# A change to a kernel

A Trainium2 kernel in raw Bass for eight cores. Each change is traced through the code before it is run; then its result is given, and at the end why.

## The inputs

From the reference program:

~~~python
kernel_name = 'mk_conv_seq_d1_conv_nchw256_8d740e'
_drawn_inputs = setup_inputs
def setup_inputs(seed: int = 0):
    np.random.seed(seed)
    _w = jnp.asarray
    def _rec_inputs():
        import jax
        import jax.numpy as jnp
        _gk = jax.random.key(seed)
        x = -0.0002091 + 1 * jax.random.normal(jax.random.fold_in(_gk, 1), (32, 256, 56, 56), jnp.float32)
        return x
    x = _rec_inputs()
    def _L0_conv_setup():
        import jax, jax.numpy as jnp
        import numpy as np
        B, C, H, W = (32, 256, 56, 56)
        WS = 7
        NH = 4
        DH = 64
        CMID = 256
        EPS = 1e-05
        def _depthwise(x, w):
            return jax.lax.conv_general_dilated(x, w, window_strides=(1, 1), padding='SAME', feature_group_count=x.shape[1], dimension_numbers=('NCHW', 'OIHW', 'NCHW'))
        key = jax.random.key(seed)
        ks = jax.random.split(key, 12)
        return {'x': jax.random.normal(ks[0], (B, C, H, W), jnp.float32), 'bn_gamma': jnp.ones((C,), jnp.float32), 'bn_beta': jnp.zeros((C,), jnp.float32), 'bn_mean': jnp.zeros((C,), jnp.float32), 'bn_var': jnp.ones((C,), jnp.float32), 'w_qk': jax.random.normal(ks[1], (2 * C, C), jnp.float32) * 0.05, 'w_v': jax.random.normal(ks[2], (CMID, C), jnp.float32) * 0.05, 'w_conv3': jax.random.normal(ks[3], (CMID, 1, 3, 3), jnp.float32) * 0.1, 'w_conv5': jax.random.normal(ks[4], (CMID, 1, 5, 5), jnp.float32) * 0.1, 'w_conv7': jax.random.normal(ks[5], (CMID, 1, 7, 7), jnp.float32) * 0.1, 'attn_w': jax.random.uniform(ks[6], (1, CMID, 1, 1), jnp.float32), 'c3_w': jax.random.uniform(ks[7], (1, CMID, 1, 1), jnp.float32), 'c5_w': jax.random.uniform(ks[8], (1, CMID, 1, 1), jnp.float32), 'c7_w': jax.random.uniform(ks[9], (1, CMID, 1, 1), jnp.float32), 'w_proj': jax.random.normal(ks[10], (C, CMID), jnp.float32) * 0.05}
    _L0_conv_all = _L0_conv_setup()
    _L0_conv_in = {k: v for k, v in _L0_conv_all.items() if k in ('bn_gamma', 'bn_beta', 'bn_mean', 'bn_var', 'w_qk', 'w_v', 'w_conv3', 'w_conv5', 'w_conv7', 'attn_w', 'c3_w', 'c5_w', 'c7_w', 'w_proj', )}
    del _L0_conv_all
    return {
        "x": x,
        "L0_conv_bn_gamma": _L0_conv_in["bn_gamma"],
        "L0_conv_bn_beta": _L0_conv_in["bn_beta"],
        "L0_conv_bn_mean": _L0_conv_in["bn_mean"],
        "L0_conv_bn_var": _L0_conv_in["bn_var"],
        "L0_conv_w_qk": _L0_conv_in["w_qk"],
        "L0_conv_w_v": _L0_conv_in["w_v"],
        "L0_conv_w_conv3": _L0_conv_in["w_conv3"],
        "L0_conv_w_conv5": _L0_conv_in["w_conv5"],
        "L0_conv_w_conv7": _L0_conv_in["w_conv7"],
        "L0_conv_attn_w": _L0_conv_in["attn_w"],
        "L0_conv_c3_w": _L0_conv_in["c3_w"],
        "L0_conv_c5_w": _L0_conv_in["c5_w"],
        "L0_conv_c7_w": _L0_conv_in["c7_w"],
        "L0_conv_w_proj": _L0_conv_in["w_proj"],
    }
def setup_inputs(seed=0):
    import zlib
    import numpy as np
    out = dict(_drawn_inputs(seed))
    spreads = {'L0_conv_bn_gamma': (1.0, 0.2),
     'L0_conv_bn_beta': (0.0, 0.1),
     'L0_conv_bn_mean': (0.0, 0.1),
     'L0_conv_bn_var': (1.0, 0.2)}
    factors = {}
    for name, (base, spread) in spreads.items():
        noise = np.random.default_rng([zlib.crc32(name.encode()), seed]).standard_normal(out[name].shape)
        drawn = base * np.exp(spread * noise) if base else spread * noise
        out[name] = jnp.asarray(drawn.astype(out[name].dtype))
    for name, factor in factors.items():
        out[name] = (out[name] * factor).astype(out[name].dtype)
    return out
~~~

## The kernel

This version passes the check below. Parts that the changes do not touch are left out, as marked.

~~~python
from contextlib import ExitStack
import concourse.bass as bass
from concourse import mybir
ALU = mybir.AluOpType
ACT = mybir.ActivationFunctionType
F32 = mybir.dt.float32
F16 = mybir.dt.float16
AX_X = mybir.AxisListType.X
NCORES = 8
P = 128
WS = 7
T = WS * WS
DH = 64
EPS = 1e-5
def window_attention_block(nc, x, w_qk_t, w_v_t, w_proj_t, bn, attn_w, conv7, conv5, conv3, conv_w, out):
    B, C, HW = x.shape
    H = W = 56
    N1, N2 = H // WS, W // WS
    KC = C // P
    ROW = N2 * T
    PAD = ROW + DH - T
    PAIRS = N2 // 2
    CP = P
    T2 = 2 * T
    BANK = 512
    WB = BANK // P
    NW = N1 * N2
    CB = BANK // NW
    CSTEPS = CP // (2 * CB)
    YW = 4
    SCALE = float(DH) ** -0.5
    G2 = 13
    UP = 64.0
# ... lines 34 to 39 stand in the diff
    with ctx:
        def sb(name, shape, dt=F32):
            return ctx.enter_context(nc.sbuf_tensor(name, shape, dt))
        def sem(name):
            return ctx.enter_context(nc.semaphore(name))
# ... lines 45 to 51 stand in the diff
        xf = sb("xf", [P, KC, ROW])
        xn = sb("xn", [P, 2, 2, KC, N2, DH], F16)
        q = sb("q", [P, 2, KC, PAD], F16)
        k = sb("k", [P, 2, KC, ROW], F16)
        kd_flat = sb("kd", [P, 2 * KC * 2 * ROW], F16)
        vc = sb("vc", [P, NW * CP])
        O = sb("O", [P, 2, N1, ROW])
# ... lines 59 to 65 stand in the diff
        rs = sb("rs", [P, 2, N2])
        wqk = sb("wqk", [P, 2, KC, 2 * C], F16)
        wv = sb("wv", [P, 2, KC, 2, CP], F16)
        wp = sb("wp", [P, 2, 2, C], F16)
        ident = sb("ident", [P, P])
        zero = sb("zero", [P, 1])
        bnp = sb("bnp", [P, 4, KC])
        bna = sb("bna", [P, 5, KC])
# ... lines 74 to 84 stand in the diff
        weff_flat = xc_flat[0:T, NS:NS + NF].rearrange("p (u c) -> p u c", u=2)
        weff = xc_flat[0:T, NS:NS + NF].rearrange("p (u o e d) -> p u o e d", u=2, o=KC, e=2)
        stage, used = O[:].rearrange("p e r t -> p (e r t)"), [0]
        def staged(n, parts=P):
            used[0] += n
            return stage[0:parts, used[0] - n:used[0]]
        NQ, NV = KC * 2 * C, KC * 2 * CP
        w_in = staged(NQ + NV + 2 * C)
        w7 = staged(KC * T).rearrange("p (o a b) -> p o a b", a=WS, b=WS)
        w5 = staged(KC * 25).rearrange("p (o a b) -> p o a b", a=5, b=5)
        w3 = staged(KC * 9).rearrange("p (o a b) -> p o a b", a=3, b=3)
        shift_f32 = staged(WS * G2 * WS, T).rearrange("p (c a b) -> p c a b", a=G2, b=WS)
        bn_loaded = sem("bn_loaded")
        loads = sem("const_loads")
        wqk_loaded = sem("wqk_loaded")
        wv_loaded = sem("wv_loaded")
        wp_loaded = sem("wp_loaded")
        pads_zero = sem("pads_zero")
        pool_chain = sem("pool_chain")
        ident_ready = sem("ident_ready")
        shift_drawn = sem("shift_drawn")
        shift_ready = sem("shift_ready")
        chain = sem("dve_chain")
        var_ready = sem("var_ready")
        aw_ready = sem("aw_ready")
        root_ready = sem("root_ready")
        bn_ready = sem("bn_ready")
        weff_ready = sem("weff_ready")
        taps_zero = sem("taps_cleared")
        weff_t_done = sem("weff_transposed")
        weff_hi = sem("weff_hi")
        weff_lo = sem("weff_lo")
        taps_done = sem("taps_in_psum")
        taps_hi = sem("taps_hi")
        taps_lo = sem("taps_lo")
        wqk_hi = sem("wqk_hi")
        wqk_lo = sem("wqk_lo")
        weights_hi = sem("weights_hi")
# ... lines 123 to 125 left out
        x_loaded = sem("x_loaded")
        stored = sem("stored")
        xf_ready = sem("xf_ready")
# ... lines 129 to 132 left out
        qk_lo = sem("qk_lo")
# ... lines 134 to 136 left out
        v_lo = sem("v_lo")
        s_done = sem("s_done")
        max_ready = sem("max_ready")
        s_read = sem("s_read")
        exp_ready = sem("exp_ready")
        sum_ready = sem("sum_ready")
        rec_ready = sem("rec_ready")
        p_ready = sem("p_ready")
# ... lines 145 to 151 stand in the diff
        conv_read = sem("conv_read")
        conv_read_b = sem("conv_second_read")
        ct_done = sem("ct_done")
        xcs_ready = sem("xcs_ready")
# ... lines 156 to 159 left out
        res_done = sem("res_done")
        R1, R2, R4 = N1, 2 * N1, 4 * N1
# ... lines 162 to 166 left out
        x_v = x.rearrange("b (k p) n -> b p k n", p=P)
        out_v = out.rearrange("b (k p) n -> b p k n", p=P)
        def rows_of(t, lo, hi):
            return t.rearrange("p (a i w) -> p a i w", a=WS, i=N1)[:, :, lo:hi]
        PIECES = 8
        def piece(t, c):
            n = HW * KC // PIECES
            kc, at = divmod(c * n, HW)
# ... lines 175 to 178 left out
        def tokens(t):
            return t.rearrange("p (j t) -> p j t", t=T)
        Pw = Pn[:, :, :, :, 0:T].rearrange("p (b r) o e k -> p b (r o e) k", b=2)
        S = ps[:, SB:SB + 2, 0:ROW].rearrange("p b (g k) -> p b g k", k=T)
        vq = vc[:].bitcast(F16).rearrange("p (u x c y) -> p u x c y", u=2, x=NW // YW, y=YW)
        conv = vc[0:T2].rearrange("p (h x c y) -> p h x c y", h=2, x=NW // YW, y=YW // 2)
        tap_cols = taps[:, 0:2 * CP * T2].rearrange("p (u c k) -> p u c k", u=2, c=CP)
        taps_f32 = taps[:].bitcast(F32)
        TAP_WORDS = (2 * CP * T2 + P - T2) // 2
# ... lines 188 to 194 stand in the diff
            n = slice((1 - half) * C, (2 - half) * C)
            return wqk[:, u, :, n], w_in[:, 0:NQ].rearrange("p (k n) -> p k n", k=KC)[:, :, n]
        def window(n):
# ... lines 198 to 205 stand in the diff
            return vq[:, u, x, ob * DH:(ob + 1) * DH, y]
        def pt_source(b):
            return ps[:, OB + b].rearrange("p (g q) -> p g q", q=DH)[:, :, 0:T]
        def conv_part(s, b):
            cps = slice((2 * s + b) * CB, (2 * s + b + 1) * CB)
            return conv[:, :, :, cps], ps[0:T2, CONVB[s] + b].rearrange("p (n h x y) -> p h x n y", n=CB, h=2, y=YW // 2)
# ... lines 212 to 224 stand in the diff
        def _(sp):
            def load(n, pieces):
                for c in pieces:
                    sp.dma_start(piece(xb[:, n % 2], c), piece(x_v[n], c)).then_inc(x_loaded, 16)
            def store(n, pieces):
                for c in pieces:
                    sp.dma_start(piece(out_v[n], c), piece(xb[:, n % 2], c)).then_inc(stored, 16)
            sp.dma_start(bnp[:], bn).then_inc(bn_loaded, 16)
# ... lines 233 to 273 stand in the diff
                    sp.wait_ge(res_done, B * R2 + 2 * (hi - 1) + kc + 1)
                    sp.dma_start(rows_of(out_v[last][:, kc], lo, hi),
                                 rows_of(xb[:, last % 2, kc], lo, hi)).then_inc(stored, 16)
            sp.wait_ge(stored, (last * PIECES + KC * (len(cuts) - 1)) * 16)
        @block.gpsimd
        def _(pool):
            nc.gpsimd.memset(zero[:], 0.0).then_inc(pads_zero, 1)
            nc.gpsimd.memset(ident[:], 0.0).then_inc(pool_chain, 1)
            nc.gpsimd.memset(ones[:], 1.0).then_inc(pool_chain, 1)
            nc.gpsimd.memset(shift_f32, 0.0).then_inc(pool_chain, 1)
            pool.wait_ge(pool_chain, 3)
            nc.gpsimd.affine_select(out=ident[:], in_=ident[:], compare_op=ALU.not_equal, fill=1.0, base=0,
                                    pattern=[[-1, P]], channel_multiplier=1).then_inc(ident_ready, 1)
            nc.gpsimd.memset(xn[:].rearrange("p u b k j t -> p (u b k j) t")[:, :, T:], 0.0).then_inc(pads_zero, 1)
            nc.gpsimd.memset(q[:].rearrange("p u o t -> p (u o) t")[:, :, ROW:], 0.0).then_inc(pads_zero, 1)
            nc.gpsimd.memset(kd_flat[:].bitcast(F32), 0.0).then_inc(pads_zero, 1)
            nc.gpsimd.memset(Pn[:].rearrange("p r o e k -> p (r o e) k")[:, :, T:], 0.0).then_inc(pads_zero, 1)
# ... lines 291 to 302 left out
            def split_xn(i, r):
                if r >= 2:
                    pool.wait_ge(v_done, i * R2 + 2 * (r - 1))
                    pool.wait_ge(qk_done, i * R4 + 4 * (r - 1))
                pool.wait_ge(xf_ready, KC * (i * R1 + r + 1))
                whole = xf[:].rearrange("p k (j t) -> p k j t", t=T)
                high, low = (xn[:, u, r % 2, :, :, 0:T] for u in range(2))
                nc.gpsimd.tensor_tensor(high, whole, ones[:].unsqueeze(2).unsqueeze(3).broadcast_to([P, KC, N2, T]),
                                        ALU.mult).then_inc(xn_hi, 1)
                pool.wait_ge(xn_hi, i * R1 + r)
                nc.gpsimd.tensor_tensor(low, whole, high, ALU.subtract).then_inc(xn_lo, 1)
            def normalise_p(i, r):
                for b in range(2):
                    pool.wait_ge(rec_ready, i * R2 + 2 * r + b + 1)
                    nc.gpsimd.tensor_tensor(Pw[:, b], Pw[:, b], rs[:, b].unsqueeze(2).broadcast_to([P, N2, T]),
                                            ALU.mult).then_inc(p_ready, 1)
            def xc_low(i, r):
                for b in range(2 if r < xc_pool(i) else 1):
                    t = slice(b * WB * T, (b + 1) * WB * T)
                    pool.wait_ge(xc_hi, i * R2 + 2 * r + b + 1)
# ... lines 323 to 329 stand in the diff
                ahead = i + 1 < B
                for r in range(1, N1):
                    normalise_p(i, r)
                    if ahead or r + 2 < N1:
# ... lines 334 to 336 left out
                if ahead:
                    normalise_p(i, N1)
                    split_xn(i, N1 + 2)
        @block.tensor
# ... lines 341 to 348 stand in the diff
                pe.wait_ge(shift_ready, 1)
                pe.wait_ge(weff_lo, 1)
# ... lines 351 to 363 stand in the diff
                m.then_inc(taps_done, 1)
# ... lines 365 to 376 stand in the diff
            def project_v(i, r, b):
# ... lines 378 to 398 stand in the diff
                b, s = p // 2, (p % 2 * KC + ob) * T2
                if r and g % N2 == 0:
                    pe.wait_ge(s_read, i * R2 + 2 * (r - 1) + b + 1)
                for n, (u, v) in enumerate(PASSES):
# ... lines 403 to 406 left out
            def all_scores(i, r):
                scores_start(i, r)
                for g in range(2 * N2):
                    scores(i, r, g)
# ... lines 411 to 419 stand in the diff
                        for ob in range(KC):
                            s = ((p % 2) * KC + ob) * P
                            m = nc.tensor.transpose(ps[:, OB + b, s:s + P],
# ... lines 423 to 436 stand in the diff
                if s == 0 and b == 0:
                    pe.wait_ge(v_lo, (i + 1) * R2)
                before = max((n for n in range(s) if CONVB[n] == first), default=None)
                if before is not None:
# ... lines 441 to 448 stand in the diff
                    cp = (2 * s + b) * CB + n8
                    for n, (u, v) in enumerate(PASSES):
                        at = (u * CP + cp) * T2
                        to = ps[:, first + b, n8 * NW:(n8 + 1) * NW].rearrange("p (h x y) -> p x h y", h=2, y=YW // 2)
# ... lines 453 to 455 left out
            def convolve(i, steps):
                for s in steps:
                    for b in range(2):
                        convolve_bank(i, s, b)
            def transpose_conv(i, r):
                if r == 0:
                    pe.wait_ge(conv_read, (i + 1) * CSTEPS)
                    pe.wait_ge(conv_read_b, (i + 1) * CSTEPS)
# ... lines 464 to 471 left out
            def project_out(i, r):
# ... lines 473 to 478 left out
                for ob in range(KC):
                    if r:
                        pe.wait_ge(res_done, (i + 1) * R2 + 2 * (r - 1) + ob + 1)
                    elif i + 1 < B:
                        pe.wait_ge(v_lo, (i + 1) * R2 + ob + 1)
# ... lines 484 to 489 left out
            pe.wait_ge(ident_ready, 1)
            pe.wait_ge(bn_ready, 1)
            for _ in range(WARM_UP):
                nc.tensor.transpose(ps[:, OB, 0:P], ident[:], ident[:])
            pe.wait_ge(pads_zero, 5)
            for half in range(2):
# ... lines 496 to 532 stand in the diff
                if ahead:
                    project_v(i, N1, 1)
                transpose_conv(i, 1)
                if ahead:
# ... lines 537 to 542 left out
                            scores(i, N1, g)
                    project_out(i, r)
        @block.scalar
        def _(act):
# ... lines 547 to 552 stand in the diff
            def normalise(i, r, halves=range(KC)):
                image = i + r // N1
                if image == 0 and r == 0:
                    act.wait_ge(x_first, 16 * KC)
                elif image == 0 and r == 1:
                    act.wait_ge(x_second, 16 * KC)
                elif image == 0 and r == 4:
                    act.wait_ge(x_loaded, 16 * KC)
                elif r == N1:
                    act.wait_ge(x_loaded, (KC + image * PIECES) * 16)
                if r:
                    act.wait_ge(xn_lo, i * R1 + r)
                for kc in halves:
                    nc.scalar.activation(
                        xf[:, kc].rearrange("p (j a b) -> p j a b", a=WS, b=WS),
                        pixels(xb[:, image % 2, kc], r % N1), ACT.Identity,
                        bias=bna[:, 3, kc:kc + 1], scale=bna[:, 2, kc:kc + 1]).then_inc(xf_ready, 1)
            def qk_high(i, r, groups):
                if r and 0 in groups:
                    act.wait_ge(s_done, i * R2 + 2 * r)
                for g in groups:
                    act.wait_ge(qk_done, i * R4 + 4 * r + g + 1)
                    nc.scalar.mul(*qk_parts(0, g), 1.0 / UP).then_inc(qk_hi, 1)
            def v_high(i, r, banks=range(2)):
                for b in banks:
                    if r == N1 and b == 0:
                        act.wait_ge(ct_done, i * R2 + 2)
                    act.wait_ge(v_done, i * R2 + 2 * r + b + 1)
                    for dst, src in v_parts(0, r, b):
                        m = nc.scalar.mul(dst, src, 1.0 / UP)
                    m.then_inc(v_hi, 1)
            def exponentials(i, r, halves=range(2)):
                for b in halves:
                    act.wait_ge(s_read, i * R2 + 2 * r + b + 1)
                    nc.scalar.activation(Pw[:, b], Pw[:, b], ACT.Exp, scale=SCALE).then_inc(exp_ready, 1)
            def pt_high(i, r, banks):
                for b in banks:
                    act.wait_ge(pt_done, i * R2 + 2 * r + b + 1)
# ... lines 591 to 602 stand in the diff
                act.wait_ge(conv_done, i * C2 + 2 * s + 1)
                nc.scalar.mul(*conv_part(s, 0), 1.0 / (UP * UP_OUT)).then_inc(conv_read, 1)
            def xc_high(i, r):
                if r >= 2:
                    act.wait_ge(proj_done, i * R2 + 2 * (r - 1))
                for b in range(2):
                    act.wait_ge(xcs_ready, i * R2 + 2 * r + b + 1)
                    t = slice(b * WB * T, (b + 1) * WB * T)
# ... lines 611 to 620 stand in the diff
                nc.scalar.mul(*wqk_half(half, 0), UP).then_inc(wqk_hi, 1)
            act.wait_ge(wv_loaded, 16)
            nc.scalar.mul(wv[:, 0].rearrange("p k e n -> p (k e n)"), w_in[:, NQ:NQ + NV], UP).then_inc(weights_hi, 1)
            act.wait_ge(pads_zero, 5)
# ... lines 625 to 666 stand in the diff
                for s in range(2, CSTEPS):
                    read_conv(i, s)
                if ahead:
                    v_high(i, N1, (0,))
# ... lines 671 to 680 left out
        def _(dve):
            steps = [0]
            def then(ins):
                steps[0] += 1
                ins.then_inc(chain, 1)
                dve.wait_ge(chain, steps[0])
# ... lines 687 to 702 left out
            def low(dst, whole, scale, high):
                return nc.vector.scalar_tensor_tensor(out=dst, in0=whole, scalar=scale, in1=high, op0=ALU.mult,
                                                      op1=ALU.subtract)
            def weights_low(n):
                w, cols, up = ((wv, slice(NQ, NQ + NV), UP), (wp, slice(NQ + NV, NQ + NV + 2 * C), UP_OUT))[n]
                dve.wait_ge(weights_hi, n + 1)
                names = "abc"[:len(w.shape) - 2]
                flat = f"p {' '.join(names)} -> p ({' '.join(names)})"
                low(w[:, 1].rearrange(flat), w_in[:, cols], up, w[:, 0].rearrange(flat)).then_inc(weights_lo, 1)
            whole = xf[:].rearrange("p k (j t) -> p k j t", t=T)
# ... lines 713 to 719 stand in the diff
                dve.wait_ge(wqk_hi, half + 1)
                high, w = wqk_half(half, 0)
                low(wqk_half(half, 1)[0], w, UP, high).then_inc(wqk_lo, 1)
            nc.vector.memset(sm[:], 0.0).then_inc(res_done, R2)
            def qk_low(i, r, groups):
                for g in groups:
                    dve.wait_ge(qk_hi, i * R4 + 4 * r + g + 1)
                    low(*qk_parts(1, g), 1.0 / UP, qk_parts(0, g)[0]).then_inc(qk_lo, 1)
            def v_low(i, r, banks=range(2)):
                for b in banks:
                    dve.wait_ge(v_hi, i * R2 + 2 * r + b + 1)
                    for (dst, src), (high, _) in zip(v_parts(1, r, b), v_parts(0, r, b)):
                        m = low(dst, src, 1.0 / UP, high)
                    m.then_inc(v_lo, 1)
# ... lines 734 to 753 left out
            def read_conv(i, s):
# ... lines 755 to 757 left out
                dst, src = conv_part(s, 1)
                nc.vector.tensor_scalar(dst, src, 1.0 / (UP * UP_OUT), None, ALU.mult).then_inc(conv_read_b, 1)
            def combine(i, r):
                if r == 0:
                    dve.wait_ge(o_read, (i + 1) * R2)
                for b in range(2):
                    dve.wait_ge(ct_done, i * R2 + 2 * r + b + 1)
                    t = slice(b * WB * T, (b + 1) * WB * T)
                    o = O[:, :, r, t].rearrange("p e (j q) -> p e j q", q=T)
                    nc.vector.tensor_tensor(
                        o, ps[:, CTB[r % 2] + b, 0:WB * T2].rearrange("p (j e q) -> p e j q", j=WB, e=2), o,
                        ALU.add).then_inc(xcs_ready, 1)
            def xc_low(i, r):
                t = slice(WB * T, 2 * WB * T)
                dve.wait_ge(xc_hi, i * R2 + 2 * r + 2)
                nc.vector.tensor_tensor(xc[:, 1, r % 2, :, t], O[:, :, r, t], xc[:, 0, r % 2, :, t],
                                        ALU.subtract).then_inc(xc_lo_b, 1)
            def residual(i, r):
                for ob in range(KC):
                    dve.wait_ge(proj_done, i * R2 + 2 * r + ob + 1)
                    px = pixels(xb[:, i % 2, ob], r)
# ... lines 779 to 794 stand in the diff
                    mid = w7[:, ob, o:o + m, o:o + m]
# ... lines 796 to 837 stand in the diff
                combine(i, 0)
                if ahead:
                    v_low(i, N1, (0,))
                if xc_pool(i) == 0:
# ... lines 842 to 855 left out
def kernel(x, L0_conv_bn_gamma, L0_conv_bn_beta, L0_conv_bn_mean, L0_conv_bn_var, L0_conv_w_qk, L0_conv_w_v,
# ... lines 857 to 862 left out
    B, C, H, W = x.shape
    KC = C // P
# ... lines 865 to 893 left out
~~~

## The check

Each version is built for the chip and then run in the instruction-level simulator with its race detector on. The run must end, and the outputs must be finite and agree with the reference within bounds. A version can fail by a data race, a semaphore race, a deadlock, NaN or inf, wrong values, a read of memory that it has not written, or a refusal by the build. The simulator fills memory that was never written with NaN and refuses most reads of bytes that still belong to an earlier tile. The race detector takes semaphore waits and drains, with what follows from them, as order. Queue order serves between TensorE's matmuls and transposes, except in the row-tile case below; on another engine it does not order a compute instruction's write after an earlier compute instruction's read, whatever the distance. It also counts as data races, when nothing orders them, two engines on one PSUM bank and 32-partition quadrant, reads included; two matmuls from different row tiles of one tiling mode into one bank and quadrant; and two Pool instructions in which different Q7 cores both read or both write the same 16 partitions, the cores being counted from each operand's start partition. A wait on an engine's compute instruction covers its earlier compute instructions. Most reads of SBUF or PSUM bytes last written under another tensor's name are refused, padding included.

## Change 1, to the kernel above

~~~diff
--- before.py
+++ after.py
@@ -34,6 +34,7 @@
     UP_OUT = 8.0
     PASSES = ((0, 0), (0, 1), (1, 0))
     NP = len(PASSES)
+    QUARTERS = ((0, 0), (1, 1), (0, 1), (1, 0))
     TAP_GROUPS = -(-T // WB)
     WARM_UP = 15
     ctx = ExitStack()
@@ -45,7 +46,7 @@
         ps = ctx.enter_context(nc.psum_tensor("ps", [P, 8, BANK], F32))
         QKB, VB, SB, OB = 0, 2, 4, 6
         QK_ORDER = (2, 3, 0, 1)
-        CONVB = (VB, SB, QKB, VB, SB, OB, SB, QKB)
+        CONVB = (QKB, SB, VB, QKB, SB, VB, OB, SB)
         CTB = (OB, QKB)
         LAST_V = max(n for n, bank in enumerate(CONVB) if bank == VB)
         xb = sb("xb", [P, 2, KC, HW])
@@ -59,7 +60,6 @@
         taps = sb("taps", [P, 2 * CP * T2 + P - T2], F16)
         Pn = sb("Pn", [P, PAIRS, KC, 2, DH])
         pt = sb("pt", [P, 2, 2, ROW], F16)
-        PT_flat = sb("PT", [P, 2 * 2 * 2 * ROW], F16)
         xc_flat = sb("xc", [P, 2 * 2 * 2 * ROW], F16)
         mx = sb("mx", [P, 2, N2])
         sm = sb("sm", [P, 2, N2])
@@ -74,11 +74,10 @@
         consts = sb("consts", [P, 2, KC])
         aw = sb("aw", [P, 2])
         ones = sb("ones", [P, 1])
+        warm = sb("warm", [P, 1])
         cw = sb("cw", [P, 3, KC])
         kd = kd_flat[:].rearrange("p (u o e w t) -> p u o e w t", u=2, o=KC, e=2, t=T)
         kd_rows = kd_flat[:].rearrange("p (u o e t) -> p u o e t", u=2, o=KC, e=2)
-        PT = PT_flat[:].rearrange("p (u e r o w q) -> p u e r o w q", u=2, e=2, r=PAIRS, o=KC, w=2)
-        PT_rows = PT_flat[:].rearrange("p (u e b q) -> p u e b q", u=2, e=2, b=2)
         xc = xc_flat[:].rearrange("p (u r e t) -> p u r e t", u=2, r=2, e=2)
         NS, NF = WS * G2 * WS, 2 * C
         shift = xc_flat[0:T, 0:NS].rearrange("p (c a b) -> p c a b", a=G2, b=WS)
@@ -145,7 +144,6 @@
         pt_done = sem("pt_done")
         pt_hi = sem("pt_hi")
         pt_lo = sem("pt_lo")
-        p_spread = sem("p_spread")
         pv_done = sem("pv_done")
         o_read = sem("o_read")
         conv_done = sem("conv_done")
@@ -188,7 +186,7 @@
         DVE_CLEARS, ACT_CLEARS = TAP_WORDS // 8, TAP_WORDS // 8
         CLEAR = TAP_WORDS // 16
         def qk_parts(u, g):
-            src = ps[:, QKB + g % 2, 0:ROW]
+            src = ps[:, (QKB, QKB + 1, VB, VB + 1)[g], 0:ROW]
             h = QK_ORDER[g]
             return (q[:, u, h, 0:ROW] if h < KC else k[:, u, h - KC]), src
         def wqk_half(half, u):
@@ -198,8 +196,9 @@
             return divmod(n, YW)
         def v_parts(u, r, b):
             x0 = (r % N1 * N2 + b * WB) // YW
+            bank = (VB if r == N1 else QKB) + b
             return [(vq[:, u, x0 + x],
-                     ps[:, VB + b, x * YW * CP:(x + 1) * YW * CP].rearrange("p (y c) -> p c y", y=YW))
+                     ps[:, bank, x * YW * CP:(x + 1) * YW * CP].rearrange("p (y c) -> p c y", y=YW))
                     for x in range(WB // YW)]
         def v_head(u, n, ob):
             x, y = window(n)
@@ -212,13 +211,12 @@
         def tap_part(g, u, e):
             n = min(WB, T - g * WB)
             return (tap_cols[DH * e:DH * e + T, u, :, T * e + g * WB:T * e + g * WB + n],
-                    ps[DH * e:DH * e + T, OB + u, 0:n * P].rearrange("p (k c) -> p c k", k=n))
-        TAPS_BY_ROW = (0, 0, 1, 3, 5, 7, 9, 11, TAP_GROUPS)
-        def v_leads(i, r):
-            return i == 0 or r != 1
+                    ps[DH * e:DH * e + T, SB + u, 0:n * P].rearrange("p (k c) -> p c k", k=n))
+        TAPS_BY_ROW = (0, 0, 0, 3, 5, 7, 9, 11, TAP_GROUPS)
         SCORES_BY_ROW = (0, 8, 12)
         SHIFT_ROWS, SUM_ROWS = (2, 3), (5, 6)
-        CONV_BEFORE = 3
+        CONV_BEFORE, CONV_BEFORE_LAST = 2, 3
+        LOADS_BY_ROW = {3: range(0, 3), 4: range(3, 6), 5: range(6, PIECES)}
         TAPS_IN_ROW = [range(*TAPS_BY_ROW[r:r + 2]) for r in range(N1)]
         block = ctx.enter_context(nc.Block())
         @block.sync
@@ -233,41 +231,33 @@
             for kc in range(KC):
                 sp.dma_start(rows_of(xb[:, 0, kc], 0, 1), rows_of(x_v[0][:, kc], 0, 1)).then_inc(x_first, 16)
             sp.dma_start(w_in[:, 0:NQ], w_qk_t).then_inc(wqk_loaded, 16)
-            for dst, src in ((w7, conv7), (w5, conv5), (w3, conv3), (cw[:], conv_w), (aw[:], attn_w)):
-                sp.dma_start(dst, src).then_inc(loads, 16)
             sp.dma_start(w_in[:, NQ:NQ + NV], w_v_t).then_inc(wv_loaded, 16)
             for kc in range(KC):
                 sp.dma_start(rows_of(xb[:, 0, kc], 1, 4), rows_of(x_v[0][:, kc], 1, 4)).then_inc(x_second, 16)
+            for dst, src in ((w7, conv7), (w5, conv5), (w3, conv3), (cw[:], conv_w), (aw[:], attn_w)):
+                sp.dma_start(dst, src).then_inc(loads, 16)
             sp.dma_start(w_in[:, NQ + NV:], w_proj_t).then_inc(wp_loaded, 16)
+            for kc in range(KC):
+                sp.dma_start(rows_of(xb[:, 0, kc], 4, N1), rows_of(x_v[0][:, kc], 4, N1)).then_inc(x_loaded, 16)
             def spread_k(i, r):
                 sp.wait_ge(qk_lo, i * R4 + 4 * r + KC)
                 for e in range(2):
                     p = slice(DH * e, DH * (e + 1))
                     sp.dma_start(kd_rows[p, :, :, e], k[p]).then_inc(k_spread, 16)
-            def spread_p(i, r):
-                if i == 0 and r == 0:
-                    sp.wait_ge(pads_zero, 6)
-                sp.wait_ge(pt_lo, i * R2 + 2 * (r + 1))
-                for e in range(2):
-                    p = slice(DH * e, DH * (e + 1))
-                    sp.dma_start(PT_rows[p, :, e], pt[p]).then_inc(p_spread, 16)
             spread_k(0, 0)
-            for kc in range(KC):
-                sp.dma_start(rows_of(xb[:, 0, kc], 4, N1), rows_of(x_v[0][:, kc], 4, N1)).then_inc(x_loaded, 16)
             half = PIECES // 2
             for i in range(B):
                 for r in range(1, N1 + 1):
                     if r < N1 or i + 1 < B:
                         spread_k(i, r)
-                    spread_p(i, r - 1)
                     if i and r <= 2:
                         if r == 1:
                             sp.wait_ge(res_done, (i + 1) * R2)
                         store(i - 1, range((r - 1) * half, r * half))
-                    if i + 1 < B and r in (3, 4):
+                    if i + 1 < B and r in LOADS_BY_ROW:
                         if r == 3:
                             sp.wait_ge(stored, i * PIECES * 16)
-                        load(i + 1, range((r - 3) * half, (r - 2) * half))
+                        load(i + 1, LOADS_BY_ROW[r])
             last, cuts = B - 1, (0, 5, N1)
             for lo, hi in zip(cuts, cuts[1:]):
                 for kc in range(KC):
@@ -323,7 +313,6 @@
                     nc.gpsimd.tensor_tensor(xc[:, 1, r % 2, :, t], O[:, :, r, t], xc[:, 0, r % 2, :, t],
                                             ALU.subtract).then_inc(xc_lo, 1)
             split_xn(0, 1)
-            nc.gpsimd.memset(PT_flat[:].bitcast(F32), 0.0).then_inc(pads_zero, 1)
             split_xn(0, 2)
             normalise_p(0, 0)
             for i in range(B):
@@ -341,8 +330,9 @@
         def _(pe):
             def transpose_weff():
                 pe.wait_ge(weff_ready, 1)
+                pe.wait_ge(s_read, 2)
                 for ob in range(KC):
-                    m = nc.tensor.transpose(ps[0:T, OB, ob * P:(ob + 1) * P],
+                    m = nc.tensor.transpose(ps[0:T, SB, ob * P:(ob + 1) * P],
                                             w7[:, ob].rearrange("p a b -> p (a b)"), ident[:])
                 m.then_inc(weff_t_done, 1)
             def build_taps(r, g):
@@ -351,13 +341,12 @@
                 if g:
                     pe.wait_ge(taps_hi, g)
                     pe.wait_ge(taps_lo, g)
-                if r >= 2:
-                    pe.wait_ge(o_read, 2 * (r - 1))
+                pe.wait_ge(s_read, 2 * r)
                 for k in range(g * WB, min(g * WB + WB, T)):
                     a, b = k // WS, k % WS
                     for u in range(2):
                         for e in range(2):
-                            to = ps[DH * e:DH * e + T, OB + u, (k % WB) * P:(k % WB + 1) * P]
+                            to = ps[DH * e:DH * e + T, SB + u, (k % WB) * P:(k % WB + 1) * P]
                             m = nc.tensor.matmul(to.rearrange("p (o d) -> p o d", d=DH),
                                                  shift[:, b, WS - 1 - a:2 * WS - 1 - a].rearrange("p a b -> p (a b)"),
                                                  weff[:, u, :, e], start=True, stop=True)
@@ -365,12 +354,16 @@
             def project_qk(i, r, groups):
                 pe.wait_ge(xn_lo, i * R1 + r + 1)
                 for g in groups:
-                    if r or g >= 2:
-                        pe.wait_ge(qk_lo, i * R4 + 4 * r + g - 1)
+                    if r and g < 2:
+                        pe.wait_ge(v_lo, i * R2 + 2 * (r - 1) + g + 1)
+                    elif r == 1:
+                        pe.wait_ge(res_done, (i + 1) * R2)
+                    if r and g >= 2:
+                        pe.wait_ge(qk_lo, i * R4 + 4 * (r - 1) + g + 1)
                     h = QK_ORDER[g]
                     for n, (u, v) in enumerate(PASSES):
                         for kc in range(KC):
-                            m = nc.tensor.matmul(tokens(ps[:, QKB + g % 2, 0:ROW]), wqk[:, u, kc, h * P:(h + 1) * P],
+                            m = nc.tensor.matmul(tokens(qk_parts(0, g)[1]), wqk[:, u, kc, h * P:(h + 1) * P],
                                                  xn[:, v, r % 2, kc, :, 0:T], start=(n == 0 and kc == 0),
                                                  stop=(n == NP - 1 and kc == KC - 1))
                     m.then_inc(qk_done, 1)
@@ -378,21 +371,25 @@
                 pe.wait_ge(xn_lo, i * R1 + r + 1)
                 if r == N1:
                     pe.wait_ge((conv_read, conv_read_b)[b], i * CSTEPS + LAST_V + 1)
-                elif r:
-                    pe.wait_ge(v_lo, i * R2 + 2 * (r - 1) + b + 1)
-                    if r == 1:
-                        pe.wait_ge(res_done, (i + 1) * R2)
+                else:
+                    pe.wait_ge(qk_lo, i * R4 + 4 * r + b + 1)
+                bank = (VB if r == N1 else QKB) + b
                 for j in range(b * WB, (b + 1) * WB):
                     for n, (u, v) in enumerate(PASSES):
                         for kc in range(KC):
                             for e in range(2):
-                                m = nc.tensor.matmul(ps[DH * e:DH * (e + 1), VB + b, j % WB * CP:(j % WB + 1) * CP],
+                                m = nc.tensor.matmul(ps[DH * e:DH * (e + 1), bank, j % WB * CP:(j % WB + 1) * CP],
                                                      xn[:, u, r % 2, kc, j], wv[:, v, kc, e],
                                                      start=(n == 0 and kc == 0), stop=(n == NP - 1 and kc == KC - 1))
                 m.then_inc(v_done, 1)
             def scores_start(i, r):
                 pe.wait_ge(qk_lo, i * R4 + 4 * (r + 1))
                 pe.wait_ge(k_spread, (i * R1 + r + 1) * 2 * 16)
+                if i == 0 and r == 1:
+                    pe.wait_ge(weff_lo, 1)
+                if i == 0 and r < N1:
+                    pe.wait_ge(taps_hi, TAPS_BY_ROW[r + 1])
+                    pe.wait_ge(taps_lo, TAPS_BY_ROW[r + 1])
             def scores(i, r, g):
                 p, ob, w = g // 4, g // 2 % 2, g % 2
                 t = (2 * p + w) * T
@@ -411,9 +408,6 @@
             def transpose_p(i, r):
                 if r:
                     pe.wait_ge(o_read, i * R2 + 2 * r)
-                if i == 0:
-                    pe.wait_ge(taps_hi, TAPS_BY_ROW[min(r + 2, N1)])
-                    pe.wait_ge(taps_lo, TAPS_BY_ROW[min(r + 2, N1)])
                 for b in range(2):
                     pe.wait_ge(p_ready, i * R2 + 2 * r + b + 1)
                     for p in range(2 * b, 2 * b + 2):
@@ -423,14 +417,17 @@
                                                     Pn[:, p, ob].rearrange("p e k -> p (e k)"), ident[:])
                     m.then_inc(pt_done, 1)
             def attend(i, r):
-                pe.wait_ge(p_spread, (i * R1 + r + 1) * 2 * 16)
+                pe.wait_ge(pt_lo, i * R2 + 2 * (r + 1))
                 pe.wait_ge(v_lo, i * R2 + 2 * (r + 1))
                 for j in range(N2):
                     for n, (u, v) in enumerate(PASSES):
-                        for ob in range(KC):
-                            to = ps[DH * ob:DH * (ob + 1), OB + j // WB, j % WB * T2:(j % WB + 1) * T2]
-                            m = nc.tensor.matmul(tokens(to), v_head(u, r * N2 + j, ob),
-                                                 PT[:, v, :, j // 2, ob, j % 2], start=(n == 0), stop=(n == NP - 1))
+                        for e, ob in QUARTERS:
+                            rows = slice(DH * e, DH * (e + 1))
+                            at = (j // 2 % 2 * KC + ob) * T2 + j % 2 * T
+                            m = nc.tensor.matmul(ps[DH * ob:DH * (ob + 1), OB + e, j * T:(j + 1) * T],
+                                                 v_head(u, r * N2 + j, ob)[rows],
+                                                 pt[rows, v, j // WB, at:at + T],
+                                                 start=(n == 0), stop=(n == NP - 1))
                 m.then_inc(pv_done, 1)
             def convolve_bank(i, s, b):
                 first = CONVB[s]
@@ -441,8 +438,8 @@
                     pe.wait_ge((conv_read, conv_read_b)[b], i * CSTEPS + before + 1)
                 elif first == SB:
                     pe.wait_ge(s_read, (i + 1) * R2)
-                elif first == QKB and i + 1 < B:
-                    pe.wait_ge(qk_lo, (i + 1) * R4 + 4)
+                elif first in (QKB, VB) and i + 1 < B:
+                    pe.wait_ge(qk_lo, (i + 1) * R4 + 4 * (first == VB) + 2 * (first == QKB))
                 elif first == OB:
                     pe.wait_ge(o_read, (i + 1) * R2)
                 for n8 in range(CB):
@@ -496,37 +493,35 @@
                 pe.wait_ge(wqk_lo, half + 1)
                 project_qk(0, 0, (2 * half, 2 * half + 1))
             pe.wait_ge(weights_lo, 1)
-            for e in range(2):
-                project_v(0, 0, e)
-            transpose_weff()
+            for b in range(2):
+                project_v(0, 0, b)
             all_scores(0, 0)
-            for g in TAPS_IN_ROW[0]:
-                build_taps(0, g)
             for i in range(B):
                 ahead = i + 1 < B
                 for r in range(1, N1 + 1):
                     taps_here = TAPS_IN_ROW[r] if i == 0 and r < N1 else ()
-                    if r < N1 and v_leads(i, r):
-                        project_v(i, r, 0)
-                        for g in taps_here[0:1]:
-                            build_taps(r, g)
-                        project_v(i, r, 1)
-                        for g in taps_here[1:]:
-                            build_taps(r, g)
+                    before = 0 if r < N1 else CONV_BEFORE if ahead else CONV_BEFORE_LAST
                     if r < N1 or ahead:
                         project_qk(i, r, (0, 1))
-                    transpose_p(i, r - 1)
+                    for g in taps_here[0:1]:
+                        build_taps(r, g)
                     if r < N1 or ahead:
                         project_qk(i, r, (2, 3))
-                    if r < N1 and not v_leads(i, r):
+                    else:
+                        convolve(i, range(before))
+                    transpose_p(i, r - 1)
+                    if i == 0 and r == 1:
+                        transpose_weff()
+                    for g in taps_here[1:]:
+                        build_taps(r, g)
+                    if r < N1:
                         for b in range(2):
                             project_v(i, r, b)
-                    if r < N1:
                         all_scores(i, r)
-                    else:
-                        convolve(i, range(CONV_BEFORE))
+                    elif ahead:
+                        convolve(i, range(before))
                     attend(i, r - 1)
-                convolve(i, range(CONV_BEFORE, CSTEPS))
+                convolve(i, range(before, CSTEPS))
                 if ahead:
                     project_v(i, N1, 0)
                 transpose_conv(i, 0)
@@ -547,6 +542,7 @@
             act.wait_ge(var_ready, 1)
             nc.scalar.activation(bna[:, 1], bna[:, 0], ACT.Sqrt).then_inc(root_ready, 1)
             act.wait_ge(pads_zero, 1)
+            nc.scalar.activation(warm[:], zero[:], ACT.Exp)
             nc.scalar.copy(taps_f32[:, DVE_CLEARS:DVE_CLEARS + ACT_CLEARS],
                            zero[:].broadcast_to([P, ACT_CLEARS])).then_inc(taps_zero, 1)
             act.wait_ge(bn_ready, 1)
@@ -591,12 +587,8 @@
                     nc.scalar.copy(tokens(pt[:, 0, b]), pt_source(b)).then_inc(pt_hi, 1)
             def read_o(i, r):
                 act.wait_ge(pv_done, i * R1 + r + 1)
-                if i == 0 and r == 0:
-                    act.wait_ge(aw_ready, 1)
                 for e in range(2):
-                    nc.scalar.mul(O[:, e, r].rearrange("p (b j q) -> p b j q", b=2, j=WB),
-                                  ps[:, OB:OB + 2, 0:WB * T2].rearrange("p b (j e q) -> p e b j q", e=2, q=T)[:, e],
-                                  aw[:, e:e + 1]).then_inc(o_read, 1)
+                    nc.scalar.mul(O[:, e, r], ps[:, OB + e, 0:ROW], aw[:, e:e + 1]).then_inc(o_read, 1)
             def read_conv(i, s):
                 if s == 0:
                     act.wait_ge(pv_done, (i + 1) * R1)
@@ -611,10 +603,9 @@
                     nc.scalar.copy(xc[:, 0, r % 2, :, t], O[:, :, r, t]).then_inc(xc_hi, 1)
             def read_taps(g):
                 act.wait_ge(taps_done, g + 1)
-                for u in range(2 - g % 2):
-                    for e in range(2):
-                        m = nc.scalar.copy(*tap_part(g, u, e))
-                    m.then_inc((taps_hi, taps_lo)[u], 1)
+                for e in range(2):
+                    m = nc.scalar.copy(*tap_part(g, 0, e))
+                m.then_inc(taps_hi, 1)
             normalise(0, 0)
             act.wait_ge(wqk_loaded, 16)
             for half in range(2):
@@ -625,42 +616,40 @@
             qk_high(0, 0, (0, 1))
             normalise(0, 1)
             qk_high(0, 0, (2, 3))
-            act.wait_ge(loads, 16 * 5)
-            nc.scalar.mul(aw[:], aw[:], 1.0 / UP_OUT).then_inc(aw_ready, 1)
-            act.wait_ge(wp_loaded, 16)
-            nc.scalar.mul(wp[:, 0].rearrange("p e n -> p (e n)"), w_in[:, NQ + NV:], UP_OUT).then_inc(weights_hi, 1)
-            for e in range(2):
-                v_high(0, 0, (e,))
-            act.wait_ge(weff_t_done, 1)
-            nc.scalar.mul(weff_flat[:, 0], ps[0:T, OB, 0:C], UP).then_inc(weff_hi, 1)
+            v_high(0, 0)
             normalise(0, 2)
-            act.wait_ge(taps_zero, 3)
-            for g in TAPS_IN_ROW[0]:
-                read_taps(g)
             for i in range(B):
                 ahead = i + 1 < B
                 for r in range(1, N1 + 1):
                     taps_here = TAPS_IN_ROW[r] if i == 0 and r < N1 else ()
                     if i == 0 or r > 1:
                         exponentials(i, r - 1)
+                    if r < N1 or ahead:
+                        qk_high(i, r, (0, 1))
                     if r >= 2:
                         read_o(i, r - 2)
-                    lead = (0, 1) if r < N1 and v_leads(i, r) else ()
-                    v_high(i, r, lead[0:1])
-                    for g in taps_here:
+                    for g in taps_here[0:1]:
                         read_taps(g)
-                    if r < N1 or ahead:
-                        qk_high(i, r, (0,))
-                    v_high(i, r, lead[1:2])
-                    if r < N1 or ahead:
-                        qk_high(i, r, (1,))
-                    pt_high(i, r - 1, (0, 1))
+                    if r < N1 and (ahead or r + 2 < N1):
+                        normalise(i, r + 2, (0,))
                     if r < N1 or ahead:
                         qk_high(i, r, (2, 3))
-                    if r < N1 and not v_leads(i, r):
+                    pt_high(i, r - 1, (0, 1))
+                    if i == 0 and r == 1:
+                        act.wait_ge(weff_t_done, 1)
+                        nc.scalar.mul(weff_flat[:, 0], ps[0:T, SB, 0:C], UP).then_inc(weff_hi, 1)
+                        act.wait_ge(loads, 16 * 5)
+                        nc.scalar.mul(aw[:], aw[:], 1.0 / UP_OUT).then_inc(aw_ready, 1)
+                        act.wait_ge(wp_loaded, 16)
+                        nc.scalar.mul(wp[:, 0].rearrange("p e n -> p (e n)"), w_in[:, NQ + NV:],
+                                      UP_OUT).then_inc(weights_hi, 1)
+                        act.wait_ge(taps_zero, 3)
+                    for g in taps_here[1:]:
+                        read_taps(g)
+                    if r < N1:
                         v_high(i, r)
-                    if r < N1 and (ahead or r + 2 < N1):
-                        normalise(i, r + 2)
+                        if ahead or r + 2 < N1:
+                            normalise(i, r + 2, (1,))
                 for s in (0, 1):
                     read_conv(i, s)
                 read_o(i, N1 - 1)
@@ -713,7 +702,8 @@
             high0, low0 = (xn[:, u, 0, :, :, 0:T] for u in range(2))
             for kc in range(KC):
                 dve.wait_ge(xf_ready, kc + 1)
-                then(nc.vector.tensor_copy(high0[:, kc], whole[:, kc]))
+                then(nc.vector.tensor_tensor(high0[:, kc], whole[:, kc],
+                                             ones[:].unsqueeze(2).broadcast_to([P, N2, T]), ALU.mult))
                 m = nc.vector.tensor_tensor(low0[:, kc], whole[:, kc], high0[:, kc], ALU.subtract)
             m.then_inc(xn_lo, 1)
             for half in range(2):
@@ -779,16 +769,11 @@
                     nc.vector.tensor_tensor(px, ps[:, VB + ob, 0:ROW].rearrange("p (j a b) -> p j a b", a=WS, b=WS),
                                             px, ALU.add).then_inc(res_done, 1)
             def read_taps(g):
-                if g % 2 == 0:
-                    return
                 dve.wait_ge(taps_done, g + 1)
                 for e in range(2):
                     m = nc.vector.tensor_copy(*tap_part(g, 1, e))
                 m.then_inc(taps_lo, 1)
-            weights_low(0)
-            qk_low(0, 0, (0, 1))
-            dve.wait_ge(loads, 16 * 5)
-            for ob in range(KC):
+            def merge_taps(ob):
                 then(nc.vector.tensor_scalar(w7[:, ob], w7[:, ob], cw[:, 0, ob:ob + 1], None, ALU.mult))
                 for n, (w, m) in enumerate(((w5, 5), (w3, 3))):
                     o = (WS - m) // 2
@@ -796,42 +781,40 @@
                     then(nc.vector.scalar_tensor_tensor(out=mid, in0=w[:, ob], scalar=cw[:, n + 1, ob:ob + 1],
                                                         in1=mid, op0=ALU.mult, op1=ALU.add))
                 one = w7[:, ob, WS // 2, WS // 2:WS // 2 + 1]
-                m = nc.vector.tensor_scalar(one, one, 1.0, None, ALU.add)
-                if ob + 1 < KC:
-                    then(m)
-            m.then_inc(weff_ready, 1)
+                return nc.vector.tensor_scalar(one, one, 1.0, None, ALU.add)
+            weights_low(0)
+            qk_low(0, 0, (0, 1))
+            dve.wait_ge(loads, 16 * 5)
+            then(merge_taps(0))
             qk_low(0, 0, (2, 3))
-            dve.wait_ge(shift_drawn, 1)
-            nc.vector.tensor_copy(shift, shift_f32).then_inc(shift_ready, 1)
             v_low(0, 0)
-            dve.wait_ge(weff_hi, 1)
-            low(weff_flat[:, 1], ps[0:T, OB, 0:C], UP, weff_flat[:, 0]).then_inc(weff_lo, 1)
             softmax_shift(0, 0)
-            weights_low(1)
-            dve.wait_ge(taps_zero, 3)
-            for g in TAPS_IN_ROW[0]:
-                read_taps(g)
             for i in range(B):
                 ahead = i + 1 < B
                 for r in range(1, N1 + 1):
                     taps_here = TAPS_IN_ROW[r] if i == 0 and r < N1 else ()
                     if i == 0 or r > 1:
                         softmax_sum(i, r - 1)
-                    lead = (0, 1) if r < N1 and v_leads(i, r) else ()
-                    v_low(i, r, lead[0:1])
-                    for g in taps_here:
+                    if i == 0 and r == 1:
+                        merge_taps(1).then_inc(weff_ready, 1)
+                        dve.wait_ge(shift_drawn, 1)
+                        nc.vector.tensor_copy(shift, shift_f32).then_inc(shift_ready, 1)
+                    if r < N1 or ahead:
+                        qk_low(i, r, (0, 1))
+                    for g in taps_here[0:1]:
                         read_taps(g)
                     if r < N1 or ahead:
-                        qk_low(i, r, (0,))
-                    v_low(i, r, lead[1:2])
-                    if r < N1 or ahead:
-                        qk_low(i, r, (1,))
+                        qk_low(i, r, (2, 3))
                     pt_low(i, r - 1, (0, 1))
-                    if r < N1 or ahead:
-                        qk_low(i, r, (2, 3))
-                    if r < N1 and not v_leads(i, r):
+                    if i == 0 and r == 1:
+                        dve.wait_ge(weff_hi, 1)
+                        low(weff_flat[:, 1], ps[0:T, SB, 0:C], UP, weff_flat[:, 0]).then_inc(weff_lo, 1)
+                        weights_low(1)
+                        dve.wait_ge(taps_zero, 3)
+                    for g in taps_here[1:]:
+                        read_taps(g)
+                    if r < N1:
                         v_low(i, r)
-                    if r < N1:
                         softmax_shift(i, r)
                 for s in range(CSTEPS):
                     read_conv(i, s)
~~~

### Trace

1. The hunks in order.
- Constants: adds QUARTERS.
- PSUM: CONVB becomes (QKB,SB,VB,QKB,SB,VB,OB,SB).
- Buffers and semaphores: PT and `p_spread` go; `warm` [P,1] comes.
- `qk_parts` uses banks QKB, QKB+1, VB, VB+1. `v_parts` uses QKB for r<N1 and VB for r==N1. `tap_part` reads SB+u.
- TAPS_BY_ROW, CONV_BEFORE and LOADS_BY_ROW are new or changed.
- SP: DMA order changes and `spread_p` is gone.
- Pool: the PT memset is gone.
- PE: waits and order change, and `attend` uses 64-row tiles.
- ACT: adds a warm Exp, drops the `aw_ready` wait, moves setup into r==1 and splits `normalise`.
- DVE: the first high split reads `ones`, `merge_taps` is split, and every group's low taps are read here.

2. Sizes: N1=N2=8, ROW=392, R2=16, R4=32, CSTEPS=8, TAP_GROUPS=13. CONVB has 8 entries and LAST_V=5. Tap rows are empty for 0 and 1, then 0-2, 3-4, 5-6, 7-8, 9-10 and 11-12, which makes 13 groups. The sizes agree.

3. Does `attend` index `pt` correctly? The transpose puts (e k) on partitions and (p%2, ob, w, q) on columns. `pt_source` keeps 49 of each 64, so window j starts at ((j//2%2)*2+ob)*98+(j%2)*49, which is `at`. Bank half j//WB matches p//2. Partitions 64e..64e+63 hold head half e in both `vq` and `pt`. Their padding comes from the zero pads of `xn` and `Pn`. Output OB+e, columns j*49, matches `read_o`.

4. Do row tiles share a bank? Row tile e writes only OB+e, and `ob` picks the partition half. The four running groups lie in four different bank-and-half pairs, so one `start=True` does not clear another's bits. `pt_lo` at 2(r+1) covers both readers of OB and OB+1.

5. Can `pt` be overwritten while read? `pt_high(r)` waits `pt_done`. Those transposes follow the earlier `attend` on PE, and for r>0 they also wait `o_read` 2r. A wait on the transpose covers the earlier matmuls.

6. QK and V banks. `project_v(0,0,b)` waits `qk_lo` b+1, and QKB+b was read by then. `project_qk(0,1,g)` waits `v_lo` g+1 for g<2; for g>=2 it waits `res_done` 16 (preloaded by the `sm` memset) and `qk_lo` 3 or 4. A middle trip, r=4, waits `v_lo` 7,8 and `qk_lo` 15,16.
At i=1, r=1, `v_lo` 17 comes from VB, while QKB was last used by `transpose_conv(0,7)`. Is that read ordered? `combine(0,7)` gives `xcs_ready`, then `xc_high`, then the low half. The operand waits of `project_out` are left out, but row 7's residual needs that projection, and in `project_qk` `res_done` is waited on only for g>=2. The first QKB write thus rests on the unprinted operand waits of `project_out`, which this change leaves alone.

7. Convolution banks. Step 0 takes QKB after `qk_lo` (i+1)*32+2, step 1 takes SB after `s_read` (i+1)*16, and step 2 takes VB after +4. With 2 or 3 steps before `attend`, no bank repeats, so no `conv_read` is needed before `pv_done`; no cycle. In the last image `v_lo` and the `qk_lo` wait in `scores_start` cover QKB and VB. `project_v(i,8,b)` waits for 6 reads, the last VB step being 5.

8. Taps in SB. `transpose_weff` waits `s_read` 2; `scores_start(0,1)` waits `weff_lo`. `build_taps(2,0)` waits `s_read` 4, and scores of row 2 wait `taps_hi` and `taps_lo` 3. ACT reads SB and DVE reads SB+1. Row 7 waits 13. A wait for 0 already occurs as `sp.wait_ge(stored, 0)`.

9. Is `aw` read unordered now? Its ACT write precedes the `wp` multiply, whose `weights_hi` 2 DVE awaits in `weights_low(1)`. DVE then runs `softmax_shift(0,1)`, and ACT waits that `s_read` in `exponentials(0,1)` before `read_o(0,0)`. The order follows transitively.

10. Staging in O: rows 0-2 cover w_qk, rows 2-3 w_v, rows 3-5 w_proj, row 5 the depthwise weights, and rows 5-7 `shift_f32`. `read_o(0,0)` comes after `pv_done` 1, behind both w_qk halves. The others are read in loop r=1, before rows 2 and up are written.

11. `x_loaded`: `normalise(0,4)` awaits 32 in ACT's loop 2, both halves. Image 1's loads start after `spread_k(0,3)` needs `qk_lo` 14, which follows that wait. No foreign increment can meet it. `pads_zero` now ends at 5, and the only wait for 6 went with `spread_p`.

12. Loop r=1 by hand. PE does qk, `transpose_p(0,0)`, weff, v, scores, attend. ACT does exp, qk, half a normalise (`xn_lo` 3, from `split_xn(0,2)`), pt, weff, v. DVE does sum, merge, qk, pt, weff, v. Each wait names earlier work, so no cycle forms. At r=2, `normalise(0,4)` needs `split_xn(0,3)`, behind `normalise_p(0,1)`, whose exp and sum come first.

13. The new DVE read: `nc.vector.tensor_tensor(high0[:, kc], whole[:, kc], ones[:]...)`. Who writes `ones`? Pool does: `memset(ones[:], 1.0).then_inc(pool_chain, 1)`, after `zero` and `ident`. The old `tensor_copy` needed no Pool data. What orders the read? DVE waits `xf_ready` kc+1 from ACT's `normalise(0,0)`. ACT before that waits `var_ready`, `pads_zero` 1, `bn_ready` and `x_first`. `pads_zero` 1 is the `zero` memset, which precedes `ones`, so it covers nothing later. ACT's wait for 5 comes after `normalise(0,0)`. PE waits `ident_ready`, but DVE has no PE wait yet, and DVE's `shift_drawn` wait is later still.

14. Could another path close it? `then` only waits DVE's own `chain`, and SP's loads of `bn` and x wait on no Pool work. Only DVE's unprinted batch-norm and clearing lines could hold a Pool wait. Nothing printed there needed one before, and the diff adds none. The Trainium skill's overview says engines are unsynchronised except through semaphores, so a memset that usually finishes early is still unordered.

15. Weighing. Banks, row tiles, `aw`, staging and the loop order close. What stays open is `ones`: a Pool write against the first DVE split, with no printed edge, met near the start of the run. The forecast is a data race on `ones`, with the left-out DVE lines as the main way it could pass.

Verdict before the run: it fails with a data race (chance of passing: 36 in 100).

### Result

The version failed with a data race.

~~~text
RaceCondition: Single-core race (core 0)
READ(ones) without proper synchronization with prior op WRITE(ones) which is Pool instruction #7, but this READ is only synchronized with Pool instructions through #5.
Prior Instruction I-230 :  PL Memset out=[dt.float32@ones_set:[[1, 128], [1, 1]]] mode=Const constant=1065353216  update:S[pool_chain]++1
Current Instruction I-13909 : DVE TensorTensor wait:S[xf_ready]>=1 out=[dt.float16@xn_set:[[4096, 128], [64, 8], [1, 49]]] in=[dt.float32@xf_set:[[784, 128], [1, 392]], dt.float32@ones_set:[[1, 128], [0, 8], [0, 49]]] op=AluOpType.mult  update:S[dve_chain]++1
~~~

## Trying a fix

Step 13 found this fault: the race names DVE's first split, waiting `xf_ready` 1 and ordered only through Pool instruction 5, while the `ones` memset is Pool instruction 7. A DVE wait on `ident_ready` supplies the edge, since Pool waits `pool_chain` 3 before that `affine_select`.

~~~diff
--- before.py
+++ after.py
@@ -701,4 +701,5 @@
             whole = xf[:].rearrange("p k (j t) -> p k j t", t=T)
             high0, low0 = (xn[:, u, 0, :, :, 0:T] for u in range(2))
+            dve.wait_ge(ident_ready, 1)
             for kc in range(KC):
                 dve.wait_ge(xf_ready, kc + 1)
~~~

`ident_ready` 1 follows Pool's own wait for all three early memsets, so the read of `ones` is ordered. Printed Pool code before it waits on no DVE work, so no cycle should form, and no other printed increment reaches that semaphore. What remains is a second fault hidden behind this early one, in the moved banks or the 64-row tiles; the trace closes most of those, so a pass is likelier. Chance of passing: 77 in 100.

The patched version passed the check.

The run confirms that the wait orders the first DVE split's read of `ones` and that no second fault was hidden behind it in the simulator; the patched version was not run on a chip. The patch cures the fault and keeps the change. It also holds DVE for the `shift_f32` memset and the `affine_select`, which the read does not need. Moving the `ones` memset ahead of the `zero` memset, which ACT's `pads_zero` 1 wait covers before `normalise(0, 0)`, is another place to mend (not run).

## Why change 1 failed

The deciding rule comes from the message and from the Trainium skill's architecture overview: engines run in parallel and are ordered only through semaphores. Before the change these lines needed no such order, because a copy has no constant operand. A chip is exposed as well, since DVE could multiply by stale bytes and spoil `high0`. The loads and the activation ahead of the read do not order it after that memset (not run on a chip).

The trace in hindsight. Steps 13 and 14 decided it.

Step 10 is false in "The others are read in loop r=1". The `wv` multiply and `weights_low(0)` read w_v before the loop, and `merge_taps(0)` reads its half of the depthwise weights there too. At r=1 come the reads of w_proj, of the other half of the depthwise weights by `merge_taps(1)`, of `shift_f32`, and of both merged halves of `w7` by `transpose_weff`. The conclusion holds.

Step 6 rested on the left-out operand waits of `project_out`, step 12 on Pool's left-out split lines, and step 4 on the unprinted `pt_low`. Step 14's doubt about hidden DVE lines is settled: they hold no wait that covers `ones`. The patched version's pass clears the other places for the simulator only.

To carry over. When an instruction gains an operand that another engine fills, find the instruction that writes it and check that the reader's waits, directly or through other engines, cover that write, not only an earlier one on the same engine.
